# A change to a kernel

A Trainium2 kernel in Tile for eight cores. Each change is traced through the code before it is run; then its result is given, and at the end why.

## The inputs

From the reference program:

~~~python
kernel_name = 'mk_recurrent_d1_jaxref_r8_0b3c7f'
~~~

The reference program's inputs, by name, type and shape, before any split over the cores:

~~~text
L0_attn_hidden_states: bfloat16 [2, 1024, 512]
L0_attn_Wq: bfloat16 [4096, 512]
L0_attn_Wk: bfloat16 [1024, 512]
L0_attn_Wv: bfloat16 [1024, 512]
L0_attn_Wo: bfloat16 [512, 4096]
L0_attn_Wg: bfloat16 [4096, 512]
L0_attn_Win: bfloat16 [32, 512]
L0_attn_dt_bias: bfloat16 [32]
L0_attn_A_log_bias: bfloat16 [32]
L0_attn_gnorm_w: bfloat16 [128]
L0_ffn_gate: bfloat16 [8, 16]
L0_ffn_kernel: bfloat16 [512, 512]
L0_ffn_bias: bfloat16 [512]
L0_ffn_lora_A: bfloat16 [16, 32, 512]
L0_ffn_lora_B: bfloat16 [16, 512, 32]
L0_ffn_lora_A_shared: bfloat16 [32, 512]
L0_ffn_lora_B_shared: bfloat16 [512, 32]
~~~

## The kernel

This version passes the check below.

~~~python
import numpy as np
import ml_dtypes
from concourse import bass, mybir
BF = mybir.dt.bfloat16
F32 = mybir.dt.float32
F16 = mybir.dt.float16
ACT = mybir.ActivationFunctionType
ALU = mybir.AluOpType
ALL = ("core_a", "core_b", "hbm")
GROUPS = [list(range(8))]
def input_shard_spec():
    return {
        "L0_attn_Wq": (ALL, None),
        "L0_attn_Wk": (ALL, None),
        "L0_attn_Wv": (ALL, None),
        "L0_attn_Wg": (ALL, None),
        "L0_attn_Win": (ALL, None),
        "L0_attn_Wo": (None, ALL),
        "L0_attn_dt_bias": (ALL,),
        "L0_attn_A_log_bias": (ALL,),
        "L0_ffn_kernel": (None, ALL),
        "L0_ffn_bias": (ALL,),
        "L0_ffn_lora_B": (None, ALL, None),
        "L0_ffn_lora_B_shared": (ALL, None),
    }
def bf(a):
    return np.asarray(a, np.float32).astype(ml_dtypes.bfloat16)
def rope_tables():
    inv = 1.0 / 10000.0 ** (np.arange(0, 128, 2, dtype=np.float32) / 128)
    ang = np.arange(1024, dtype=np.float32)[:, None] * inv
    cos = np.concatenate([np.cos(ang)] * 2, -1).T
    sin = np.concatenate([-np.sin(ang), np.sin(ang)], -1).T
    return np.ascontiguousarray(cos), np.ascontiguousarray(sin)
def kernel(tc, ins, outs):
    from contextlib import ExitStack
    with ExitStack() as es:
        build(tc, {k: v for k, v in ins.items()}, outs[0], es)
PIECES = [(0, 4), (4, 4), (8, 4), (12, 3), (15, 1)]
def build(tc, ins, out, es):
    nc = tc.nc
    V, A, P, T, S = nc.vector, nc.scalar, nc.gpsimd, nc.tensor, nc.sync
    g = {k[3:]: v for k, v in ins.items()}
    x = g["attn_hidden_states"]
    pid = nc.sync.partition_id()
    ii = np.arange(128)
    cos_np, sin_np = rope_tables()
    c_id = nc.inline_tensor(bf(np.eye(128)), "c_id")
    c_tri = nc.inline_tensor((ii[:, None] <= ii[None, :]).astype(np.float32), "c_tri")
    c_trs = nc.inline_tensor((ii[:, None] > ii[None, :]).astype(np.float32), "c_trs")
    c_neg = nc.inline_tensor(bf(np.where(ii[:, None] > ii[None, :], -1e30, 0.0)), "c_neg")
    c_cos = nc.inline_tensor(cos_np, "c_cos")
    c_sin = nc.inline_tensor(sin_np, "c_sin")
    rr0 = np.zeros((32, 4, 128), np.float32)
    for r in range(3, 23):
        rr0[r, (r - 3) % 4] = 1.0
    c_rr = nc.inline_tensor(bf(rr0.reshape(32, 512)), "c_rr")
    sel = np.zeros((16, 4, 128), np.float32)
    for kt in range(4):
        for p in range(128):
            sel[4 * kt + p // 32, kt, p] = 1.0
    c_sel = nc.inline_tensor(bf(sel.reshape(16, 512)), "c_sel")
    dl = (ii[:, None] % 32 == np.arange(32)[None, :]).astype(np.float32)
    c_dl = nc.inline_tensor(bf(dl), "c_dl")
    const = es.enter_context(tc.tile_pool(name="const", bufs=1))
    work = es.enter_context(tc.tile_pool(name="work", bufs=2))
    ps = es.enter_context(tc.tile_pool(name="ps", bufs=1, space=bass.MemoryType.PSUM))
    dram = es.enter_context(tc.tile_pool(name="dram", bufs=1, space=bass.MemoryType.DRAM))
    def ct(shape, dt, name, tag=None, bufs=1):
        return const.tile(shape, dt, name=name, tag=tag or name, bufs=bufs)
    def wt(shape, dt, name, bufs=2):
        return work.tile(shape, dt, name=name, tag=name, bufs=bufs)
    def pt(tag, shape=(128, 512), dt=F32):
        if tag == "pa":
            rot[0] += 1
            tag = f"pa{rot[0] % 4}"
        return ps.tile(list(shape), dt, name=tag, tag=tag, bufs=1)
    rot = [0]
    early = ["pa", "pa", "psY", "pa", "pa"]
    turn = [0]
    def pe(shape=(128, 512), dt=F32):
        if not early:
            return pt("pa", shape, dt)
        turn[0] += 1
        return pt(early[turn[0] % len(early)], shape, dt)
    def load(eng, name, src, shape, dt=BF, tag=None, bufs=1):
        t = ct(shape, dt, name, tag, bufs)
        eng.dma_start(out=t[:], in_=src)
        return t
    ET = mybir.EngineType
    es.enter_context(tc.manual_schedule(engines={ET.PE, ET.Activation, ET.DVE, ET.Pool, ET.SP}))
    xt = ct([128, 2, 512], BF, "xt")
    for b in range(2):
        S.dma_start(out=xt[:, b, :], in_=x[b, bass.ds(pid * 128, 128), :])
    ident = load(A, "ident", c_id[:, :], [128, 128])
    win_n = load(A, "win_n", g["attn_Win"][:, :], [4, 512])
    al_b = load(A, "al_b", g["attn_A_log_bias"][None, :].broadcast_to((128, 4)), [128, 4])
    wk_n = load(A, "wk_n", g["attn_Wk"][:, :], [128, 512])
    dtb_b = load(A, "dtb_b", g["attn_dt_bias"][None, :].broadcast_to((128, 4)), [128, 4])
    wq_n = load(S, "wq_n", g["attn_Wq"].rearrange("(h p) k -> p h k", p=128), [128, 4, 512], tag="t4", bufs=4)
    cosT = ct([128, 1024], F32, "cosT")
    sinT = ct([128, 1024], F32, "sinT")
    S.dma_start(out=cosT[0:64, 0:512], in_=c_cos[0:64, 0:512])
    S.dma_start(out=sinT[0:64, 0:512], in_=c_sin[0:64, 0:512])
    wv_n = load(S, "wv_n", g["attn_Wv"][:, :], [128, 512])
    rrc = load(S, "rrc", c_rr[:, :].rearrange("r (h i) -> r h i", h=4), [32, 4, 128])
    mhalf = ct([128, 4], F32, "mhalf")
    V.memset(mhalf[:], -0.5)
    ones_f = ct([128, 128], F32, "ones_f")
    V.memset(ones_f[:], 1.0)
    ones_b = ct([128, 1], BF, "ones_b")
    V.memset(ones_b[:], 1.0)
    LL = ct([128, 2, 8, 128], BF, "LL")
    RR = ct([128, 2, 4, 8, 128], BF, "RR")
    idh = ct([128, 128], F16, "idh")
    V.tensor_copy(out=idh[:], in_=ident[:])
    wqT = ct([128, 4, 512], BF, "wqT")
    wgT = ct([128, 4, 512], BF, "wgT")
    wkT = ct([128, 4, 128], BF, "wkT")
    wvT = ct([128, 4, 128], BF, "wvT")
    wiT = ct([128, 4, 4], BF, "wiT")
    woT = ct([128, 4, 512], BF, "woT")
    def tr_small(dst, src_w):
        tp = pt("pa", (128, 512), BF)
        for k in range(4):
            T.transpose(out=tp[:, k * 128 : (k + 1) * 128], in_=src_w[:, k * 128 : (k + 1) * 128], identity=ident[:])
        A.copy(out=dst[:].rearrange("p k d -> p (k d)"), in_=tp[:])
    def tr_big(dst, src_w, k, eng):
        tp = pe((128, 512), BF)
        for h in range(4):
            T.transpose(out=tp[:, h * 128 : (h + 1) * 128], in_=src_w[:, h, k * 128 : (k + 1) * 128], identity=ident[:])
        (A.copy if eng is A else V.tensor_copy)(out=dst[:, k, :], in_=tp[:])
    xna = [ct([128, 8, 4, 128], F16, f"xna{b}") for b in range(2)]
    mine = [ct([128, 4, 128], F16, f"mine{b}") for b in range(2)]
    st = ct([128, 2, 6], F32, "st")
    mv = ct([128, 2, 2], F32, "mv")
    rs = ct([128, 2], F32, "rs")
    xn = ct([128, 2, 512], F16, "xn")
    vr = ct([128, 2], F32, "vr")
    def var(b):
        V.bn_aggr(out=mv[:, b], in_=st[:, b])
        V.tensor_scalar(out=vr[:, b : b + 1], in0=mv[:, b, 1:2], scalar1=1e-5, scalar2=None, op0=ALU.add)
        P.tensor_tensor(out=rs[:, b : b + 1], in0=vr[:, b : b + 1], in1=mhalf[:, 0:1], op=ALU.pow)
    def norm(b):
        V.tensor_scalar(out=xn[:, b], in0=xt[:, b, :], scalar1=mv[:, b, 0:1], scalar2=rs[:, b : b + 1], op0=ALU.subtract, op1=ALU.mult)
        tp = pt("pa", (128, 512), F16)
        for k in range(4):
            T.transpose(out=tp[:, k * 128 : (k + 1) * 128], in_=xn[:, b, k * 128 : (k + 1) * 128], identity=idh[:])
        return tp
    def own(b, tp):
        V.tensor_copy(out=mine[b][:].rearrange("p k t -> p (k t)"), in_=tp[:])
    def spin(n):
        wp = pt("psY")
        for i in range(n):
            T.matmul(out=wp[:], lhsT=ident[:], rhs=wk_n[:], start=True, stop=True)
    P.memset(LL[:].rearrange("p b c i -> p (b c i)").bitcast(F32), 0.0)
    P.memset(LL[0:3], 1.0)
    P.memset(RR[:, 0].rearrange("p h c i -> p (h c i)").bitcast(F32), 0.0)
    with tc.collective(replica_groups=GROUPS, shared_outs=[t[:] for t in xna], sems=2) as cc:
        tp = pt("pa", (128, 4, 4), BF)
        for k in range(4):
            T.transpose(out=tp[:, k, :], in_=win_n[:, k * 128 : (k + 1) * 128], identity=ident[0:4, 0:4])
        A.copy(out=wiT[:], in_=tp[:])
        tr_small(wkT, wk_n)
        V.bn_stats(out=st[:, 0], in_=xt[:, 0, :])
        var(0)
        V.bn_stats(out=st[:, 1], in_=xt[:, 1, :])
        spin(4)
        tp0 = norm(0)
        var(1)
        own(0, tp0)
        expA = ct([128, 4], F32, "expA")
        A.activation(out=expA[:], in_=al_b[:], func=ACT.Exp)
        tr_big(wqT, wq_n, 0, A)
        own(1, norm(1))
        for b in range(2):
            inc = cc.remote_dma_broadcast_einops(xna[b][:], mine[b][:], remote_sem=cc.sems[b], repeat="R p k t -> S p R k t")
            cc.wait_inc(cc.sems[b], inc, acquire=[xna[b][:]])
    P.tensor_copy(out=cosT[64:128, 0:512], in_=cosT[0:64, 0:512])
    P.tensor_scalar(out=sinT[64:128, 0:512], in0=sinT[0:64, 0:512], scalar1=-1.0, scalar2=None, op0=ALU.mult)
    tri = ct([128, 128], F32, "tri")
    V.tensor_copy(out=tri[0:1, 0:1], in_=mine[1][0:1, 0, 0:1])
    S.dma_start(out=tri[:], in_=c_tri[:, :])
    trs = load(S, "trs", c_trs[:, :], [128, 128], F32)
    neg = load(S, "neg", c_neg[:, :], [128, 128])
    wg_n = load(S, "wg_n", g["attn_Wg"].rearrange("(h p) k -> p h k", p=128), [128, 4, 512], tag="t4", bufs=4)
    gate_t = load(S, "gate_t", g["ffn_gate"].rearrange("s n -> n s"), [16, 8])
    selc = load(S, "selc", c_sel[:, :], [16, 512])
    dlt = load(S, "dlt", c_dl[:, :], [128, 32])
    gnw = load(S, "gnw", g["attn_gnorm_w"][:, None], [128, 1])
    wo_n = load(S, "wo_n", g["attn_Wo"].rearrange("(t p) k -> p t k", p=128), [128, 4, 512], tag="t4", bufs=4)
    la = load(S, "la", g["ffn_lora_A"].rearrange("n r i -> (n r) i").rearrange("(t p) i -> p t i", p=128), [128, 4, 512], tag="t4", bufs=4)
    lb = load(S, "lb", g["ffn_lora_B"].rearrange("n o r -> o n r"), [64, 16, 32])
    las = load(S, "las", g["ffn_lora_A_shared"][:, :], [32, 512])
    lbs = load(S, "lbs", g["ffn_lora_B_shared"][:, :], [64, 32])
    kern = load(S, "kern", g["ffn_kernel"].rearrange("(t p) o -> p t o", p=128), [128, 4, 64])
    fb_b = load(S, "fb_b", g["ffn_bias"][None, :].broadcast_to((128, 64)), [128, 64])
    idf = ct([128, 128], F32, "idf")
    V.tensor_copy(out=idf[:], in_=ident[:])
    for k in range(1, 4):
        tr_big(wqT, wq_n, k, V if k == 2 else A)
    tr_small(wvT, wv_n)
    spin(5)
    P.memset(RR[:, 1].rearrange("p h c i -> p (h c i)").bitcast(F32), 0.0)
    V.tensor_copy(out=RR[0:32, 0], in_=rrc[:].unsqueeze(2).broadcast_to((32, 4, 8, 128)))
    kT = ct([128, 2, 1024], F16, "kT")
    ktm = ct([128, 2, 8, 128], BF, "ktm")
    vtm = ct([128, 2, 8, 128], BF, "vtm")
    fsl = ct([128, 2, 8, 64], F32, "fsl")
    qT, sg = {}, {}
    def proj(wT, n0, Q):
        b, q = divmod(Q, 2)
        pp = pe()
        for k in range(4):
            T.matmul(out=pp[:], lhsT=wT[:, k, n0 : n0 + 128], rhs=xna[b][:, 4 * q : 4 * q + 4, k, :], start=k == 0, stop=k == 3)
        return pp
    def rope(pp, cos, sin, dst):
        shape = list(pp.shape)
        held = {}
        def post():
            sw = wt([128, 512], F32, "sw")
            flat = pp.rearrange("p n t -> p (n t)")
            A.copy(out=sw[0:64, :], in_=flat[64:128])
            A.copy(out=sw[64:128, :], in_=flat[0:64])
            m1 = wt([128, 512], F32, "m1")
            swv = sw[:].rearrange("p (n t) -> p n t", n=shape[1])
            m1v = m1[:].rearrange("p (n t) -> p n t", n=shape[1])
            V.tensor_tensor(out=m1v, in0=pp, in1=cos.unsqueeze(1).broadcast_to(shape), op=ALU.mult)
            P.tensor_tensor(out=swv, in0=swv, in1=sin.unsqueeze(1).broadcast_to(shape), op=ALU.mult)
            held["x"] = (m1v, swv)
        def add(eng=V):
            m1v, swv = held["x"]
            eng.tensor_tensor(out=dst, in0=m1v, in1=swv, op=ALU.add)
        return post, add
    def do_v(Q):
        b, q = divmod(Q, 2)
        vp = pe((128, 4, 128))
        for j in range(4):
            for k in range(4):
                T.matmul(out=vp[:, j, :], lhsT=xna[b][:, 4 * q + j, k, :], rhs=wvT[:, k, :], start=k == 0, stop=k == 3)
        return (lambda: A.copy(out=vtm[:, b, 4 * q : 4 * q + 4, :], in_=vp[:])), None
    def do_k(Q):
        b, q = divmod(Q, 2)
        ts = slice(512 * q, 512 * q + 512)
        pp = proj(wkT, 0, Q)
        return rope(pp[:].unsqueeze(1), cosT[:, ts], sinT[:, ts], kT[:, b, ts].unsqueeze(1))
    def do_kt(Q):
        b, q = divmod(Q, 2)
        tp = pe((128, 512), F16)
        for j in range(4):
            c = 4 * q + j
            T.transpose(out=tp[:, j * 128 : (j + 1) * 128], in_=kT[:, b, c * 128 : (c + 1) * 128], identity=idh[:])
        return (lambda: A.copy(out=ktm[:, b, 4 * q : 4 * q + 4, :].rearrange("p c d -> p (c d)"), in_=tp[:])), None
    def proj_heads(wT, u):
        b, c = divmod(u, 8)
        pp = pe((128, 4, 128))
        for h in range(4):
            for k in range(4):
                T.matmul(out=pp[:, h, :], lhsT=wT[:, k, 128 * h : 128 * h + 128], rhs=xna[b][:, c, k, :], start=k == 0, stop=k == 3)
        return pp
    def do_q(u):
        c = u % 8
        qT[u] = ct([128, 4, 128], F16, f"qT{u}", tag="qT", bufs=4)
        ts = slice(128 * c, 128 * c + 128)
        return rope(proj_heads(wqT, u)[:], cosT[:, ts], sinT[:, ts], qT[u][:])
    def do_g(u):
        sg[u] = ct([128, 4, 128], BF, f"sg{u}", tag="sg", bufs=3)
        pp = proj_heads(wgT, u)
        def post():
            th = wt([128, 4, 128], BF, "th")
            A.activation(out=th[:], in_=pp[:], func=ACT.Tanh, scale=0.5)
            V.scalar_tensor_tensor(out=sg[u][:], in0=th[:], scalar=1.0, in1=pp[:], op0=ALU.add, op1=ALU.mult)
        return post, None
    def do_ffn(Q):
        b, q = divmod(Q, 2)
        fp = pt("pa", (128, 4, 64))
        for j in range(4):
            c = 4 * q + j
            for k in range(4):
                T.matmul(out=fp[:, j, :], lhsT=xna[b][:, c, k, :], rhs=weff[:, 4 * b + c // 2, k, :], start=k == 0, stop=k == 3)
        def post():
            fpre = wt([128, 4, 64], F32, "fpre", 1)
            V.tensor_tensor(out=fpre[:], in0=fp[:], in1=fb_b[:].unsqueeze(1).broadcast_to((128, 4, 64)), op=ALU.add)
            held["x"] = fpre
        def add():
            fpre = held["x"]
            fth = wt([128, 4, 64], F32, "fth", 1)
            A.activation(out=fth[:], in_=fpre[:], func=ACT.Tanh, scale=0.5)
            V.scalar_tensor_tensor(out=fsl[:, b, 4 * q : 4 * q + 4, :], in0=fth[:], scalar=1.0, in1=fpre[:], op0=ALU.add, op1=ALU.mult)
        held = {}
        return post, add
    state, Sm, qe, D, yps, ysqs, z1s, z2s, rstds, vws, parts, reds, fulls = ({} for _ in range(13))
    dt = ct([128, 2, 4, 8], F32, "dt")
    lnd = ct([128, 2, 4, 8], F32, "lnd")
    gg = ct([128, 2, 4, 8], F32, "gg")
    z = ct([128, 2, 4, 8], F32, "z")
    az = ct([128, 2, 4, 8], F32, "az")
    ggf = gg[:].rearrange("p b h c -> p (b h c)")
    rows = ct([64, 9, 128], BF, "rows")
    r1 = ct([64, 2, 128], F32, "r1")
    dr = dram.tile([9, 64, 128], BF, name="dr", tag="dr")
    egb = [ct([128, 4, 1024], BF, f"egb{b}") for b in range(2)]
    wj = ct([128, 2, 4, 8], F32, "wj")
    dec = ct([128, 2, 4, 8], F32, "dec")
    def do_dt(b):
        dtp = pt("psS", (128, 8, 4))
        for c in range(8):
            for k in range(4):
                T.matmul(out=dtp[:, c, :], lhsT=xna[b][:, c, k, :], rhs=wiT[:, k, :], start=k == 0, stop=k == 3)
        V.tensor_tensor(out=z[:, b], in0=dtp[:].rearrange("p c h -> p h c"), in1=dtb_b[:].unsqueeze(2).broadcast_to((128, 4, 8)), op=ALU.add)
    def chain0(b):
        V.scalar_tensor_tensor(out=az[:, b], in0=z[:, b], scalar=-1.0, in1=z[:, b], op0=ALU.mult, op1=ALU.max)
        A.activation(out=az[:, b], in_=az[:, b], func=ACT.Exp, scale=-1.0)
    def chain1(between):
        A.activation(out=az[:], in_=az[:], func=ACT.Ln, bias=1.0)
        V.scalar_tensor_tensor(out=dt[:], in0=z[:], scalar=0.0, in1=az[:], op0=ALU.max, op1=ALU.add)
        V.tensor_scalar(out=lnd[:], in0=dt[:], scalar1=1e-37, scalar2=None, op0=ALU.max)
        between()
        A.activation(out=lnd[:], in_=lnd[:], func=ACT.Ln)
        for b in range(2):
            V.scalar_tensor_tensor(out=gg[:, b], in0=dt[:, b], scalar=-1.0, in1=expA[:].unsqueeze(2).broadcast_to((128, 4, 8)), op0=ALU.mult, op1=ALU.mult)
    gps = []
    def chain2a():
        gp = pt("psS", (64, 2, 128))
        gps.append(gp)
        T.matmul(out=gp[:, 0, :], lhsT=ggf, rhs=tri[:], start=True, stop=True)
        T.matmul(out=gp[:, 1, :], lhsT=lnd[:].rearrange("p b h c -> p (b h c)"), rhs=idf[:], start=True, stop=True)
    def chain2b():
        gp = gps[0]
        V.tensor_copy(out=rows[:, 0, :], in_=gp[:, 0, :])
        V.tensor_tensor(out=r1[:, 0, :], in0=gp[:, 0, :], in1=rows[:, 0, :], op=ALU.subtract)
        V.tensor_copy(out=rows[:, 1, :], in_=r1[:, 0, :])
        V.tensor_tensor(out=rows[:, 2, :], in0=r1[:, 0, :], in1=rows[:, 1, :], op=ALU.subtract)
        V.tensor_copy(out=rows[:, 6, :], in_=gp[:, 1, :])
        V.tensor_tensor(out=rows[:, 7, :], in0=gp[:, 1, :], in1=rows[:, 6, :], op=ALU.subtract)
        V.tensor_scalar(out=rows[:, 3:6, :], in0=rows[:, 0:3, :], scalar1=-1.0, scalar2=None, op0=ALU.mult)
        A.activation(out=rows[:, 8, :], in_=gp[:, 0, :], func=ACT.Exp)
        S.dma_start(out=dr[0:8].rearrange("s r i -> r s i"), in_=rows[:, 0:8, :])
        S.dma_start(out=dr[8], in_=rows[:, 8, :])
        load_rows(0)
    def load_rows(b):
        rb = slice(32 * b, 32 * b + 32)
        S.dma_start(out=RR[0:3, b].rearrange("s h c i -> s (h c i)"), in_=dr[0:3, rb].rearrange("s r i -> s (r i)"))
        S.dma_start(
            out=LL[3:23, b].rearrange("r c i -> r (c i)"),
            in_=dr[3:8, rb].rearrange("s (h c) i -> s h (c i)", h=4),
        )
    def load_egb(Q):
        b, q = divmod(Q, 2)
        S.dma_start(
            out=egb[b][:, :, 512 * q : 512 * q + 512],
            in_=dr[8, 32 * b : 32 * b + 32].rearrange("(h c) i -> h (c i)", h=4)[:, 512 * q : 512 * q + 512].unsqueeze(0).broadcast_to((128, 4, 512)),
        )
    def chain3():
        sp = pt("pc", (128, 3, 64))
        T.matmul(out=sp[:, 0, :], lhsT=trs[:], rhs=ggf, start=True, stop=True)
        T.matmul(out=sp[:, 1, :], lhsT=ones_f[:], rhs=ggf, start=True, stop=True)
        T.matmul(out=sp[:, 2, :], lhsT=tri[:], rhs=ggf, start=True, stop=True)
        dp = pt("psD", (128, 4, 128))
        for h in range(4):
            T.matmul(out=dp[:, h, :], lhsT=gg[:, 0, h, 0:1].broadcast_to((128, 128)), rhs=tri[:], start=True, stop=False)
            T.matmul(out=dp[:, h, :], lhsT=ident[:], rhs=neg[:], start=False, stop=True)
        bias = ct([128, 4], F32, "bias")
        V.tensor_tensor(out=bias[:], in0=lnd[:, 0, :, 0], in1=sp[:, 2, 0:32:8], op=ALU.subtract)
        def post():
            D[0] = wt([128, 4, 128], BF, "D")
            for h in range(4):
                A.activation(out=D[0][:, h, :], in_=dp[:, h, :], func=ACT.Exp, bias=bias[:, h : h + 1])
            A.activation(out=wj[:].rearrange("p b h c -> p (b h c)"), in_=sp[:, 0, :], func=ACT.Exp)
            A.activation(out=dec[:].rearrange("p b h c -> p (b h c)"), in_=sp[:, 1, :], func=ACT.Exp)
            V.tensor_tensor(out=wj[:], in0=wj[:], in1=dt[:], op=ALU.mult)
        return post
    gnf = ct([128, 1], F32, "gnf")
    def do_woT(h):
        if h == 0:
            V.tensor_scalar(out=gnf[:], in0=gnw[:], scalar1=0.5, scalar2=None, op0=ALU.mult)
        tp = pt("pa", (128, 512), BF)
        for o in range(4):
            T.transpose(out=tp[:, o * 128 : (o + 1) * 128], in_=wo_n[:, o, h * 128 : (h + 1) * 128], identity=ident[:])
        if h % 2:
            V.tensor_scalar(out=woT[:, h, :], in0=tp[:], scalar1=gnf[:], scalar2=None, op0=ALU.mult)
        else:
            A.activation(out=woT[:, h, :], in_=tp[:], func=ACT.Copy, scale=gnf[:])
    gts = ct([128, 4, 8], BF, "gts")
    gm = ct([128, 4, 8, 32], BF, "gm")
    lbT = ct([128, 4, 64], BF, "lbT")
    lbsT = ct([32, 64], BF, "lbsT")
    ae = ct([128, 2, 512], BF, "ae")
    be = ct([128, 2, 64], BF, "be")
    base = ct([128, 4, 64], F32, "base")
    weff = ct([128, 8, 4, 64], BF, "weff")
    def ffn1():
        gtp = pt("pa", (128, 4, 8))
        for k in range(4):
            T.matmul(out=gtp[:, k, :], lhsT=selc[:, k * 128 : (k + 1) * 128], rhs=gate_t[:], start=True, stop=True)
        V.tensor_copy(out=gts[:], in_=gtp[:])
        for k in range(4):
            P.tensor_tensor(
                out=gm[:, k], in0=gts[:, k, :].unsqueeze(2).broadcast_to((128, 8, 32)),
                in1=dlt[:].unsqueeze(1).broadcast_to((128, 8, 32)), op=ALU.mult,
            )
        tp = pt("pa", (128, 4, 64), BF)
        for k in range(4):
            T.transpose(out=tp[:, k, :], in_=lb[:].rearrange("o n r -> o (n r)")[:, k * 128 : (k + 1) * 128], identity=ident[0:64, 0:64])
        A.copy(out=lbT[:], in_=tp[:])
        tp = pt("pa", (32, 64), BF)
        T.transpose(out=tp[:], in_=lbs[:], identity=ident[0:64, 0:64])
        A.copy(out=lbsT[:], in_=tp[:])
    def ffn2():
        for m in range(2):
            pp = pt("pa")
            for k in range(4):
                T.matmul(out=pp[:], lhsT=gm[:, k, 4 * m : 4 * m + 4, :].rearrange("p s r -> p (s r)"), rhs=la[:, k, :], start=k == 0, stop=k == 3)
            A.copy(out=ae[:, m, :], in_=pp[:])
            pp = pt("pa", (128, 64))
            for k in range(4):
                T.matmul(out=pp[:], lhsT=gm[:, k, 4 * m : 4 * m + 4, :].rearrange("p s r -> p (s r)"), rhs=lbT[:, k, :], start=k == 0, stop=k == 3)
            V.tensor_copy(out=be[:, m, :], in_=pp[:])
        pp = pt("pa", (128, 4, 64))
        for k in range(4):
            T.matmul(out=pp[:, k, :], lhsT=las[:, k * 128 : (k + 1) * 128], rhs=lbsT[:], start=True, stop=True)
        V.tensor_tensor(out=base[:], in0=pp[:], in1=kern[:], op=ALU.add)
    def ffn3(s):
        pp = pt("pa", (128, 4, 64))
        r0 = 32 * (s % 4)
        for k in range(4):
            T.matmul(
                out=pp[:, k, :], lhsT=ae[r0 : r0 + 32, s // 4, k * 128 : (k + 1) * 128],
                rhs=be[r0 : r0 + 32, s // 4, :], start=True, stop=True, tile_position=(r0, 0),
            )
        V.tensor_tensor(out=weff[:, s], in0=pp[:], in1=base[:], op=ALU.add)
    do_dt(0)
    chain0(0)
    kpost, kadd = do_k(0)
    kpost()
    do_dt(1)
    chain0(1)
    q0post, q0add = do_q(0)
    vpost, _ = do_v(0)
    chain1(vpost)
    kadd()
    q0post()
    chain2a()
    d0post = chain3()
    chain2b()
    for k in range(4):
        tr_big(wgT, wg_n, k, V if k % 2 else A)
    q0add()
    d0post()
    ktpost, _ = do_kt(0)
    q1post, q1add = do_q(1)
    ktpost()
    g0post, _ = do_g(0)
    q1post()
    g0post()
    early.clear()
    load_egb(0)
    V.tensor_copy(out=RR[0:32, 1], in_=rrc[:].unsqueeze(2).broadcast_to((32, 4, 8, 128)))
    load_rows(1)
    load_egb(1)
    S.dma_start(out=cosT[:, 512:1024], in_=c_cos[:, 512:1024])
    S.dma_start(out=sinT[:, 512:1024], in_=c_sin[:, 512:1024])
    xres = [
        load(S, f"xres{b}", x[b].rearrange("(c p) k -> p c k", p=128)[:, :, bass.ds(pid * 64, 64)], [128, 8, 64])
        for b in range(2)
    ]
    load_egb(2)
    load_egb(3)
    def place(u):
        b, c = divmod(u, 8)
        Q, j = divmod(u, 4)
        return b, c, Q, slice(c * 128, (c + 1) * 128), slice(j * 128, (j + 1) * 128)
    def do_d(u):
        b, c, Q, cs, js = place(u)
        dp = pt("psD")
        T.matmul(
            out=dp[:].rearrange("p (h i) -> p h i", h=4), lhsT=LL[:, b, c, :], rhs=RR[:, b, :, c, :],
            start=True, stop=False,
        )
        T.matmul(out=dp[:].rearrange("p (h i) -> p h i", h=4), lhsT=ident[:], rhs=neg[:].unsqueeze(1).broadcast_to((128, 4, 128)), start=False, stop=True)
        dps[u] = dp
    dps, sps = {}, {}
    def do_dexp(u):
        dp = dps[u]
        D[u] = wt([128, 4, 128], BF, "D")
        A.activation(out=D[u][:].rearrange("p h i -> p (h i)"), in_=dp[:], func=ACT.Exp)
    def do_s(u):
        b, c, Q, cs, js = place(u)
        sp_ = pt("psS")
        T.matmul(out=sp_[:], lhsT=kT[:, b, cs], rhs=qT[u][:], start=True, stop=True)
        sps[u] = sp_
    def do_sm(u):
        sp_ = sps[u]
        Sm[u] = wt([128, 4, 128], BF, "Sm")
        V.tensor_tensor(out=Sm[u][:].rearrange("p h i -> p (h i)"), in0=sp_[:], in1=D[u][:].rearrange("p h i -> p (h i)"), op=ALU.mult)
    def do_qe(u):
        b, c, Q, cs, js = place(u)
        if c > 0:
            qe[u] = wt([128, 4, 128], BF, "qe")
            V.tensor_tensor(out=qe[u][:], in0=qT[u][:], in1=egb[b][:, :, cs], op=ALU.mult)
    def do_y(u):
        b, c, Q, cs, js = place(u)
        yp = yps[u] = pt("psY", (128, 4, 128))
        for h in range(4):
            T.matmul(out=yp[:, h, :], lhsT=vtm[:, b, c, :], rhs=Sm[u][:, h, :], start=True, stop=c == 0)
            if c > 0:
                T.matmul(out=yp[:, h, :], lhsT=state[b, c][:, h, :], rhs=qe[u][:, h, :], start=False, stop=True)
        ysqs[u] = wt([128, 4, 128], BF, "ysq")
        A.activation(out=ysqs[u][:], in_=yp[:], func=ACT.Square)
    def do_z1(u):
        b, c, Q, cs, js = place(u)
        yp = yps[u]
        z1s[u] = wt([128, 4, 128], BF, "z1")
        V.tensor_tensor(out=z1s[u][:], in0=yp[:], in1=sg[u][:], op=ALU.mult)
    def do_vw(u):
        b, c, Q, cs, js = place(u)
        if c < 7:
            vws[u] = wt([128, 4, 128], BF, "vw")
            for h in range(4):
                A.activation(out=vws[u][:, h, :], in_=vtm[:, b, c, :], func=ACT.Copy, scale=wj[:, b, h, c : c + 1])
    sds = {}
    def do_sd(u):
        b, c, Q, cs, js = place(u)
        if 0 < c < 7:
            sds[u] = wt([128, 4, 128], F32, "sd", 2)
            P.tensor_tensor(out=sds[u][:], in0=state[b, c][:], in1=dec[:, b, :, c].unsqueeze(2).broadcast_to((128, 4, 128)), op=ALU.mult)
    cps = {}
    def do_cs(u):
        b, c, Q, cs, js = place(u)
        if c == 7:
            return
        cps[u] = pt("pc", (128, 4, 128))
        T.matmul(out=cps[u][:].rearrange("p h e -> p (h e)"), lhsT=ktm[:, b, c, :], rhs=vws[u][:].rearrange("p h e -> p (h e)"), start=True, stop=True)
    def do_state(u):
        b, c, Q, cs, js = place(u)
        if c == 7:
            return
        new = state[b, c + 1] = wt([128, 4, 128], BF, "state")
        if c == 0:
            A.copy(out=new[:], in_=cps[u][:])
        else:
            V.tensor_tensor(out=new[:], in0=cps[u][:], in1=sds[u][:], op=ALU.add)
    def do_ssq(u):
        ssp = pt("psS", (128, 4))
        for h in range(4):
            T.matmul(out=ssp[:, h : h + 1], lhsT=ysqs[u][:, h, :], rhs=ones_b[:], start=True, stop=True)
        ms = wt([128, 4], F32, "ms")
        V.tensor_scalar(out=ms[:], in0=ssp[:], scalar1=1.0 / 128, scalar2=1e-5, op0=ALU.mult, op1=ALU.add)
        rstds[u] = wt([128, 4], BF, "rstd")
        P.tensor_tensor(out=rstds[u][:], in0=ms[:], in1=mhalf[:], op=ALU.pow)
    def do_rb(u):
        rb = pt("pa", (128, 4, 128))
        for h in range(4):
            T.matmul(out=rb[:, h, :], lhsT=rstds[u][:, h : h + 1].broadcast_to((128, 128)), rhs=ident[:], start=True, stop=True)
        z2s[u] = wt([128, 4, 128], BF, "z2")
        V.tensor_tensor(out=z2s[u][:], in0=rb[:], in1=z1s[u][:], op=ALU.mult)
    def do_wo(u):
        op_ = pt("pa")
        for h in range(4):
            T.matmul(out=op_[:], lhsT=z2s[u][:, h, :], rhs=woT[:, h, :], start=h == 0, stop=h == 3)
        for i, (u0, n) in enumerate(PIECES):
            if u0 <= u < u0 + n:
                if u == u0:
                    parts[i] = ct([128, n, 512], BF, f"part{i}", tag="part", bufs=2)
                A.copy(out=parts[i][:, u - u0, :], in_=op_[:])
    def open_cc(i, gathers):
        u0, n = PIECES[i]
        reds[i] = wt([128, n, 64], BF, "red", 3)
        for p in gathers:
            fulls[p] = ct([128, 8, PIECES[p][1], 64], BF, f"full{p}", tag="full", bufs=2)
        cm = tc.collective(
            replica_groups=GROUPS, shared_outs=[reds[i][:]] + [fulls[p][:] for p in gathers],
            shared_ins=[parts[i][:]], sems=1 + len(gathers),
        )
        cc = cm.__enter__()
        inc = cc.remote_dma_broadcast_einops(
            reds[i][:], parts[i][:], remote_sem=cc.sems[0], reduce="R p u (S f) -> S p u f", op=ALU.add,
        )
        cc.wait_inc(cc.sems[0], inc, acquire=[reds[i][:]], acquire_for_writing=[parts[i][:]])
        return cm, cc
    def do_fin(i):
        u0, n = PIECES[i]
        b, c = divmod(u0, 8)
        t1 = wt([128, n, 64], F32, "t1", 1)
        V.scalar_tensor_tensor(out=t1[:], in0=reds[i][:], scalar=0.5, in1=fsl[:, b, c : c + n, :], op0=ALU.mult, op1=ALU.mult)
        fins[i] = wt([128, n, 64], BF, "fin", 2)
        V.tensor_tensor(out=fins[i][:], in0=t1[:], in1=xres[b][:, c : c + n, :], op=ALU.add)
    def do_ag(cc, i, sem):
        do_fin(i)
        inc = cc.remote_dma_broadcast_einops(fulls[i][:], fins[i][:], remote_sem=cc.sems[sem], repeat="R p u f -> S p R u f")
        cc.wait_inc(cc.sems[sem], inc, acquire=[fulls[i][:]])
    def close_cc(cm):
        cm.__exit__(None, None, None)
    fins = {}
    def do_out(i):
        u0, n = PIECES[i]
        b, c = divmod(u0, 8)
        for u in range(n):
            S.dma_start(
                out=out[b, (c + u) * 128 : (c + u + 1) * 128, :].rearrange("p (r f) -> p r f", r=8),
                in_=fulls[i][:, :, u, :],
            )
    last = {u0 + n - 1: i for i, (u0, n) in enumerate(PIECES)}
    def nothing():
        pass
    def slot_a(u):
        return do_q(u + 2) if u + 2 < 16 else (nothing, None)
    def slot_b(u):
        return do_g(u + 1) if u + 1 < 16 else (nothing, None)
    def slot_c(u):
        Q, j = divmod(u, 4)
        if Q < 3 and j:
            return (do_k, do_v, do_kt)[j - 1](Q + 1)
        if u in (4, 8, 12):
            return do_ffn(Q - 1)
        if u == 13:
            return do_ffn(3)
        return nothing, None
    late = []
    do_vw(0)
    do_s(0)
    do_sm(0)
    q1add(P)
    for u in range(16):
        Q, j = divmod(u, 4)
        more = u < 15
        do_y(u)
        do_cs(u)
        post_a, add_a = slot_a(u)
        do_state(u)
        do_z1(u)
        do_ssq(u)
        for add in late:
            add()
        late = []
        if more:
            do_d(u + 1)
        post_a()
        if more:
            do_sd(u + 1)
            do_dexp(u + 1)
            do_vw(u + 1)
            do_qe(u + 1)
        post_b, add_b = slot_c(u)
        if more:
            do_s(u + 1)
        post_b()
        if more:
            do_sm(u + 1)
        if add_a:
            add_a(P)
        if u > 0:
            do_wo(u - 1)
        post_c, add_c = slot_b(u)
        do_rb(u)
        post_c()
        late = [a for a in (add_b, add_c) if a]
        if u == 0:
            for h in range(4):
                do_woT(h)
            ffn1()
        if u == 1:
            ffn2()
        if u in (2, 3, 5, 6, 9, 10):
            ffn3({2: 0, 3: 1, 5: 2, 6: 3, 9: 4, 10: 5}[u])
        if u == 11:
            ffn3(6)
            ffn3(7)
        if u - 1 in last and last[u - 1] < 3:
            cm, cc = open_cc(last[u - 1], [last[u - 1]])
        if u - 2 in last and last[u - 2] < 3:
            i = last[u - 2]
            do_ag(cc, i, 1)
            close_cc(cm)
            do_out(i)
    cm3, cc3 = open_cc(3, [])
    close_cc(cm3)
    do_wo(15)
    cm4, cc4 = open_cc(4, [3, 4])
    do_ag(cc4, 3, 1)
    do_out(3)
    do_ag(cc4, 4, 2)
    close_cc(cm4)
    do_out(4)
~~~

## The check

Each version is built for the chip and then run in the instruction-level simulator with its race detector on. The run must end, and the outputs must be finite and agree with the reference within bounds. A version can fail by a data race, a semaphore race, a deadlock, NaN or inf, wrong values, a read of memory that it has not written, or a refusal by the build. The simulator fills memory that was never written with NaN and refuses most reads of bytes that still belong to an earlier tile. Tile gives a tile its slot at its first write; tiles of one tag take their slots in the order in which the code first writes them, while other ready work may be reordered; a deadlock over slots is found when the kernel is built. The race detector takes semaphore waits and drains, with what follows from them, as order. Queue order serves between TensorE's matmuls and transposes, except in the row-tile case below; on another engine it does not order a compute instruction's write after an earlier compute instruction's read, whatever the distance. It also counts as data races, when nothing orders them, two engines on one PSUM bank and 32-partition quadrant, reads included; two matmuls from different row tiles of one tiling mode into one bank and quadrant; and two Pool instructions in which different Q7 cores both read or both write the same 16 partitions, the cores being counted from each operand's start partition. A wait on an engine's compute instruction covers its earlier compute instructions. Most reads of SBUF or PSUM bytes last written under another tensor's name are refused, padding included.

## Change 1, to the kernel above

~~~diff
--- before.py
+++ after.py
@@ -35,7 +35,7 @@
     from contextlib import ExitStack
     with ExitStack() as es:
         build(tc, {k: v for k, v in ins.items()}, outs[0], es)
-PIECES = [(0, 4), (4, 4), (8, 4), (12, 3), (15, 1)]
+PIECES = [(0, 4), (4, 4), (8, 4), (12, 2), (14, 1), (15, 1)]
 def build(tc, ins, out, es):
     nc = tc.nc
     V, A, P, T, S = nc.vector, nc.scalar, nc.gpsimd, nc.tensor, nc.sync
@@ -442,29 +442,23 @@
     chain2a()
     d0post = chain3()
     chain2b()
-    for k in range(4):
-        tr_big(wgT, wg_n, k, V if k % 2 else A)
     q0add()
+    ktpost, _ = do_kt(0)
     d0post()
-    ktpost, _ = do_kt(0)
     q1post, q1add = do_q(1)
-    ktpost()
-    g0post, _ = do_g(0)
-    q1post()
-    g0post()
     early.clear()
-    load_egb(0)
-    V.tensor_copy(out=RR[0:32, 1], in_=rrc[:].unsqueeze(2).broadcast_to((32, 4, 8, 128)))
-    load_rows(1)
-    load_egb(1)
-    S.dma_start(out=cosT[:, 512:1024], in_=c_cos[:, 512:1024])
-    S.dma_start(out=sinT[:, 512:1024], in_=c_sin[:, 512:1024])
-    xres = [
-        load(S, f"xres{b}", x[b].rearrange("(c p) k -> p c k", p=128)[:, :, bass.ds(pid * 64, 64)], [128, 8, 64])
-        for b in range(2)
-    ]
-    load_egb(2)
-    load_egb(3)
+    def rest():
+        load_egb(0)
+        V.tensor_copy(out=RR[0:32, 1], in_=rrc[:].unsqueeze(2).broadcast_to((32, 4, 8, 128)))
+        load_rows(1)
+        load_egb(1)
+        S.dma_start(out=cosT[:, 512:1024], in_=c_cos[:, 512:1024])
+        S.dma_start(out=sinT[:, 512:1024], in_=c_sin[:, 512:1024])
+        for b in range(2):
+            S.dma_start(out=xres[b][:], in_=x[b].rearrange("(c p) k -> p c k", p=128)[:, :, bass.ds(pid * 64, 64)])
+        load_egb(2)
+        load_egb(3)
+    xres = [ct([128, 8, 64], BF, f"xres{b}") for b in range(2)]
     def place(u):
         b, c = divmod(u, 8)
         Q, j = divmod(u, 4)
@@ -515,6 +509,12 @@
         b, c, Q, cs, js = place(u)
         if c < 7:
             vws[u] = wt([128, 4, 128], BF, "vw")
+            if u == 0:
+                P.tensor_tensor(
+                    out=vws[u][:], in0=vtm[:, b, c, :].unsqueeze(1).broadcast_to((128, 4, 128)),
+                    in1=wj[:, b, :, c].unsqueeze(2).broadcast_to((128, 4, 128)), op=ALU.mult,
+                )
+                return
             for h in range(4):
                 A.activation(out=vws[u][:, h, :], in_=vtm[:, b, c, :], func=ACT.Copy, scale=wj[:, b, h, c : c + 1])
     sds = {}
@@ -616,19 +616,33 @@
             return do_ffn(3)
         return nothing, None
     late = []
-    do_vw(0)
     do_s(0)
     do_sm(0)
+    do_vw(0)
+    ktpost()
+    q1post()
+    for k in range(4):
+        tr_big(wgT, wg_n, k, V)
     q1add(P)
+    g0post, _ = do_g(0)
     for u in range(16):
         Q, j = divmod(u, 4)
         more = u < 15
         do_y(u)
         do_cs(u)
-        post_a, add_a = slot_a(u)
-        do_state(u)
-        do_z1(u)
-        do_ssq(u)
+        if u == 0:
+            g0post()
+            rest()
+        if u < 13:
+            post_a, add_a = slot_a(u)
+            do_state(u)
+            do_z1(u)
+            do_ssq(u)
+        else:
+            post_a, add_a = slot_a(u)
+            do_ssq(u)
+            do_z1(u)
+            do_state(u)
         for add in late:
             add()
         late = []
@@ -672,12 +686,17 @@
             do_ag(cc, i, 1)
             close_cc(cm)
             do_out(i)
-    cm3, cc3 = open_cc(3, [])
-    close_cc(cm3)
+        if u == 14:
+            cm, cc = open_cc(3, [])
+            close_cc(cm)
+    cm, cc = open_cc(4, [3])
     do_wo(15)
-    cm4, cc4 = open_cc(4, [3, 4])
-    do_ag(cc4, 3, 1)
+    do_ag(cc, 3, 1)
+    close_cc(cm)
     do_out(3)
-    do_ag(cc4, 4, 2)
-    close_cc(cm4)
+    cm, cc = open_cc(5, [4, 5])
+    do_ag(cc, 4, 1)
     do_out(4)
+    do_ag(cc, 5, 2)
+    close_cc(cm)
+    do_out(5)
~~~

### Trace

1. Hunks in order.
- `PIECES` becomes six pieces: lengths 4, 4, 4, 2, 1, 1. Touches tags `part` (2), `full` (2), `red` (3), `fin` (2), `t1` (1).
- Prologue: the four wgT transposes, `ktpost`, `q1post`, `do_g(0)` move later; `do_kt(0)` moves before `d0post`; the late loads become `rest()`; `xres` tiles are created without a load.
- `do_vw(0)` becomes one Pool multiply into `vws[0]`.
- Before the loop: new order of `do_s(0)`, `do_sm(0)`, `do_vw(0)`, `ktpost`, `q1post`, wgT copies all on V, `q1add(P)`, `do_g(0)`. At u == 0, `g0post` and `rest()` follow `do_cs(0)`.
- For u >= 13, ssq, z1, state replace state, z1, ssq.
- Tail: collective 3 at u == 14, collective 4 with gather 3 around `do_wo(15)`, collective 5 with gathers 4 and 5.

2. PSUM rotation. All five engines are manually scheduled, so a bank whose reader is issued behind a waiter would deadlock. Count `rot` and `turn`: win 1, wk 2, norm(0) 3, wqT k=0 (turn 1) 4, norm(1) 5; wqT k=1 (turn 2) psY, k=2 gives 6, k=3 gives 7; wvT 8; `do_k(0)` (turn 5) 9 = pa1; `do_q(0)` 10 = pa2; `do_v(0)` (turn 7) psY. New: `do_kt(0)` (turn 8) 11 = pa3; `do_q(1)` (turn 9) 12 = pa0; then `early.clear()`.
The wgT tiles take 13..16 = pa1, pa2, pa3, pa0. Their previous readers are `kpost`, `q0post`, `ktpost` and `q1post`, all issued before them. `do_g(0)` takes 17 = pa1, freed by the V copy of k=0. `do_q(2)` at u=0 takes pa2, `do_g(1)` pa3, `do_rb(0)` pa0. No bank is asked for ahead of its reader.

3. Other banks. psY: `do_y(0)` follows `do_v(0)`, read by `vpost` inside `chain1`. pc: `do_cs(0)` follows `sp`, read by `bias` and by `d0post`, both earlier. psS: `do_s(0)` follows `gp`, read in `chain2b`; then `do_ssq(0)` follows `do_sm(0)`. psD: `do_d(1)` follows `d0post`. Each is settled by a reader printed earlier in its own queue.

4. Does any queue wait on itself through another? PE at `do_cs(0)` needs `vws[0]` (Pool) and `ktm` (ACT, `ktpost`). Pool's `do_vw(0)` needs `wj`, from V's multiply at the end of `d0post`, and `vtm` from `vpost`. Pool before that holds q0's multiply, which needs only `sw` from ACT. `do_g(0)` on PE needs the V copies of wgT; V before them holds `do_sm(0)`, needing `do_s(0)` on PE, which is earlier, and q1's m1 product, which needs pa0. ACT's Square of `do_y(0)` precedes `g0post`'s Tanh, which needs `do_g(0)`, earlier on PE. The chain is acyclic.

5. Work tags. `sw` and `m1` have two slots: k, q0, q1, q2. q1 needs `kadd` (printed before `q0post`); q2 needs `q0add`, printed early. The `post_a()` of u=0 comes after both. `qT` has four slots and holds 0, 1, 2 there. `sg[0]` is written by `g0post` before `do_z1(0)`.

6. Are the bytes of `rest()` written before their first read? egb[0] first serves in `do_qe(1)` in trip 0, after `rest()`. cosT columns 512.. first serve in `do_k(1)` at u=1 and `do_q(4)` at u=2. RR[:,1] first serves in `do_d(8)`, issued at u=7; its memset, the rrc copy and `load_rows(1)` keep their order. `xres` is read in `do_fin(0)` at u=5. The closure names `xres` before its definition, but the call comes after it. All reads come after their writers.

7. Pool multiply legality. vtm is bf16 SBUF, wj fp32 SBUF, out bf16 SBUF: no PSUM operand, which the Trainium skill's PSUM page forbids for GpSimd. Mixed bf16 and fp32 inputs with a stepped broadcast scalar match `do_sd`'s form. Shapes are all (128, 4, 128); wj[:, b, :, c] is (128, 4). Values: vtm times wj per head, as the ACT Copy with scale gives. Could Pool cores cross? Every operand starts at partition 0, and its neighbours on Pool (q0 and q1 products, `q1add`) do too. The inputs come from ACT and V, so Tile's semaphores order them.

8. Tail reorder at u=13: PE runs y, cs, `do_q(15)`, ssq; V runs `ms`, z1, state. `ms` needs ysq from ACT, issued in `do_y`. State needs `sds[13]`, issued on Pool in trip 12. At u=15 `do_state` returns. z1 and rstd are both ready for `do_rb`. No dependence is reversed.

9. Pieces. `last` = {3:0, 7:1, 11:2, 13:3, 14:4, 15:5}. Trip 12 opens cc 2, trip 13 gathers and closes it. Trip 14: `do_wo(13)` completes parts[3]; `last[13]` = 3 fails `< 3`; then the new u == 14 line opens and closes cc 3. Trip 15: `do_wo(14)` fills parts[4]; u-1 = 14 gives 4 and u-2 = 13 gives 3, so neither branch fires. After the loop cc 4 reduces parts[4], and `do_wo(15)` writes parts[5]. cc 5 then reduces parts[5].

10. Slots of `part`: 0,1,0,1,0,1. parts[4] replaces parts[2], given back by `acquire_for_writing` in cc 2; parts[5] replaces parts[3], given back in cc 3 with cc 4 already entered. parts[3] over parts[1] has the same spacing (cc 2 is entered at u=12, the write is at u=13). `red`: 0,1,2,0,1,2; red5 replaces red2, read by `do_fin(2)` at u=13.

11. `full`: 0,1,0,1,0,1. full5 in cc 5 replaces full3, whose reader is `do_out(3)`, issued before `open_cc(5, ...)`. Can a faster peer write full5 while this core still stores full3? full5 is in `shared_outs`, so the collective's ready signal must cover its slot; that code is not printed. No cycle: the stores need only gather 3, which finished in cc 4.

12. `fin`: fin5 replaces fin3, whose send is in cc 4. Is the source free? Gather 4 precedes `do_fin(5)`, and a peer's readiness for full5 needs its own `do_out(3)`, after its receipt of fin3's data. So order follows if ready signals cover slots as in step 11. Semaphores: cc 4 uses indices 0 and 1 of 2; cc 5 uses 0, 1, 2 of 3. Each index gets one DMA and one wait.

13. Values: pieces 3, 4, 5 give (b,c) = (1,4), (1,6), (1,7) with n = 2, 1, 1. fsl rows 4..7 come from `do_ffn(3)`, added in trip 14, before any of the three `do_fin`. Output rows 12..15 are each stored once.

14. Weighing: no certain fault appears. The riskiest new access is the remote write of full5 (and fin5's source) over piece 3's slots; `do_out(3)` before `open_cc(5, [4, 5])`, with full5 in `shared_outs`, closes it. The forecast is a pass, with residual doubt in the unprinted collective machinery.

Verdict before the run: it passes the check (chance of passing: 86 in 100).

### Result

The version passed the check.

## Why change 1 passed

A near version deadlocked:

~~~text
concourse.bass_interp.DeadlockException: Deadlock detected!
Tile pa0_527 (needed by I-528, InstMatmult from kernel.py::130) is waiting for a slot of tag 'pa0' (without tag= or offset=, a tile's tag is its name) of pool 'ps' (bufs=1); all of that tag's slots are held by pa0_483.
If the tiles on a line above must be live at the same time, raise bufs= for their tag or give some of them another tag.
Core 0, ins I-529, InstMatmult from kernel.py::130 deadlocked waiting for instruction I-528, InstMatmult from kernel.py::130 to start in instruction I-529
[cut]
~~~

From that version to this one:

~~~diff
--- before.py
+++ after.py
@@ -621,7 +621,7 @@
     do_vw(0)
     ktpost()
+    q1post()
     for k in range(4):
         tr_big(wgT, wg_n, k, V)
-    q1post()
     q1add(P)
     g0post, _ = do_g(0)
~~~

The place most easily broken is bank `pa0` before the loop. `es.enter_context(tc.manual_schedule(engines=...))` names PE, Activation, DVE, Pool and SP, so Vector work keeps the printed order. By the rotation in `pt`, `do_q(1)` takes the 12th `pa` tile, `pa0`; the four wgT tiles take 13 to 16: pa1, pa2, pa3, pa0. Each of those tags has one slot. The k=3 transposes therefore need every reader of q1's projection to come first: two ACT copies and the `m1` multiply on Vector, all inside `q1post`.

`q1post()` ahead of `for k in range(4): tr_big(wgT, wg_n, k, V)` keeps that order. In the near version it stood after the loop. The Vector copy for k=3 then precedes q1's multiply on Vector; the copy needs the transposes, the transposes need the slot, and the slot needs the multiply. The message shows this: `pa0_527` waits for a slot held by `pa0_483`. Its line 130, counted in the kernel, is the transpose in `tr_big`. By the rotation only two `tr_big` tiles take `pa0`: wqT's k=0 tile, the first of that tag, which finds no holder, and wgT's k=3 tile. The waiter is therefore the latter, and the tile before it on the tag, the holder, is q1's projection. The rule comes from the message (one slot, held until released) and the code (fixed Vector order). That deadlock arises in the build, so no program reaches a chip.

The trace in hindsight. Step 2 decided it: recounted, the tags are as it says, and `q1post` precedes the wgT loop; step 4 places q1's multiply ahead of the copies on Vector. Step 11 is false in "gather 3, which finished in cc 4": `wait_inc` executes nothing and closing shows no completion; later uses in `acquire=`, here the stores of `do_out(3)`, wait for the count. Steps 11, 12 and 14 rested on the unprinted collective code. The pass reports no race at full5 or fin5 in the simulator; it does not identify the ordering wait, and it settles nothing about a chip.

To carry over. When copies are moved within a manually scheduled kernel whose PSUM tags rotate with one slot each, count the rotation and check that every reader of a bank's previous tile stands, on its own engine, before any instruction that depends on the next tile.
